# A change to a kernel

A Trainium2 kernel in raw Bass. Each change is traced through the code before it is run; then its result is given, and at the end why.

## The inputs

From the reference program:

~~~python
kernel_name = 'mk_perceiver_d4_seqx_r8_6fdcb4'
~~~

The reference program's inputs, by name, type and shape:

~~~text
x: float32 [16, 64, 128]
ctx_1024: float32 [16, 1601, 128]
mask_BxS2_bf1: bool [16, 1601]
L0_attn_w_qkv: float32 [128, 384]
L0_attn_b_qkv: float32 [384]
L0_attn_w_out: float32 [128, 128]
L0_attn_b_out: float32 [128]
L0_ffn_w_gate: float32 [352, 128]
L0_ffn_w_up: float32 [352, 128]
L0_ffn_w_down: float32 [128, 352]
L1_xattn_Wq: float32 [128, 1024]
L1_xattn_Wk: float32 [128, 1024]
L1_xattn_Wv: float32 [128, 1024]
L1_xattn_Wo: float32 [1024, 128]
L1_xattn_bo: float32 [128]
L1_attn_Wk: float32 [128, 128]
L1_attn_bk: float32 [128]
L1_attn_Wv: float32 [128, 512]
L1_attn_bv: float32 [512]
L1_attn_Wf: float32 [512, 128]
L1_attn_bf: float32 [128]
L1_ffn_gate_w: float32 [8, 128]
L1_ffn_fc1_w: float32 [8, 512, 128]
L1_ffn_fc1_b: float32 [8, 1, 512]
L1_ffn_fc2_w: float32 [8, 512, 128]
L1_ffn_fc2_b: float32 [8, 1, 128]
L2_xattn_w_q: float32 [128, 1024]
L2_xattn_w_k: float32 [128, 1024]
L2_xattn_w_v: float32 [128, 1024]
L2_xattn_w_o: float32 [1024, 128]
L2_attn_weight: float32 [2048, 128]
L2_ffn_w_router: float32 [8, 128]
L2_ffn_b_router: float32 [8]
L2_ffn_w_experts: float32 [8, 128, 128]
L2_ffn_b_experts: float32 [8, 128]
L3_xattn_Wq: float32 [128, 128]
L3_xattn_bq: float32 [128]
L3_xattn_Wk: float32 [128, 128]
L3_xattn_bk: float32 [128]
L3_xattn_Wv: float32 [128, 128]
L3_xattn_bv: float32 [128]
L3_xattn_Wo: float32 [128, 128]
L3_xattn_bo: float32 [128]
L3_attn_w_qkv: float32 [3072, 128]
L3_attn_w_out: float32 [128, 1024]
L3_attn_b_out: float32 [128]
L3_ffn_router_w: float32 [128, 8]
L3_ffn_w1: float32 [8, 128, 128]
L3_ffn_w2: float32 [8, 128, 128]
L3_ffn_shared_gate_up: float32 [128, 256]
L3_ffn_shared_down: float32 [128, 128]
L3_ffn_shared_gate_w: float32 [128, 1]
~~~

## The kernel

This version passes the check below. Parts that the changes do not touch are left out, as marked.

~~~python
from contextlib import ExitStack
import concourse.bass as bass
from concourse import mybir
ALU = mybir.AluOpType
ACT = mybir.ActivationFunctionType
F32 = mybir.dt.float32
F32R = mybir.dt.float32r
I32 = mybir.dt.int32
U8 = mybir.dt.uint8
X = mybir.AxisListType.X
ds = bass.ds
B, S, D = 16, 64, 128
NT = B * S // 128
K = 1601
# ... lines 15 to 21 left out
ONE = 1
SEMS = 72
def settle(eng):
    eng.nop(nofuse=True)
class Link:
    def __init__(self, eng, sem, base=0):
        self.eng, self.sem, self.base, self.n = eng, sem, base, 0
# ... lines 29 to 45 left out
        self.ident = self.keep("ident", [128, 128])
# ... lines 47 to 53 left out
    def sem(self, name):
        self.used += 1
        return self.pool[self.used - 1]
    def credit(self, sems):
        for sem in sems:
# ... lines 59 to 63 left out
        for sem in used:
            self.nc.gpsimd.sem_clear(sem)
        self.credit(used)
    def sb(self, st, name, shape, dt=F32):
        self.n += 1
        return st.enter_context(self.nc.sbuf_tensor(f"{name}_{self.n}", shape, dt))
    def ps(self, st, name, shape, dt=F32):
        self.n += 1
        return st.enter_context(self.nc.psum_tensor(f"{name}_{self.n}", shape, dt))
# ... lines 73 to 78 left out
    loaded, made, filled = c.sem("x_loaded"), c.sem("const_made"), c.sem("const_filled")
    with nc.Block() as block:
        @block.sync
        def _(sp):
            sp.dma_start(c.x[:], c.dram["x"].rearrange("(t b) s d -> (b s) t d", b=2)).then_inc(loaded, 16)
            sp.wait_ge(loaded, 16 + ONE)
# ... lines 85 to 105 left out
        loaded = [c.sem("nat_loaded0"), c.sem("nat_loaded1")]
        turned, copied = c.sem("ctx_turned"), c.sem("ctx_copied")
        stored = [c.sem("trn_stored0"), c.sem("trn_stored1")]
        ctx = c.dram["ctx_1024"]
        with nc.Block() as block:
            def load(sp, b, j):
                n = K // 128
                sp.dma_start(nat[:, j, 0:n, :], ctx[ds(b, 1), 0:n * 128, :].rearrange("b (c p) d -> p (b c) d", p=128)
                             ).then_inc(loaded[j], 16)
                sp.dma_start(nat[0:K - n * 128, j, n, :],
                             ctx[ds(b, 1), n * 128:K, :].rearrange("b p d -> p (b d)")).then_inc(loaded[j], 16)
# ... lines 117 to 167 left out
        loaded, filled = c.sem("loaded"), c.sem("filled")
# ... lines 169 to 181 left out
            def _(pool):
                for out, value in fills:
                    pool.memset(out, value).then_inc(filled, 1)
                if fills:
                    pool.wait_ge(filled, len(fills) + ONE)
# ... lines 187 to 225 left out
            def _(pe):
                for t in range(NT):
                    pe.wait_ge(xn_ready, t + 1 + ONE)
                    pe.transpose(pt[:, t, :], c.xn[:, t, :], c.ident[:]).then_inc(turned, 1)
# ... lines 230 to 236 left out
            def _(pe):
                for n, (out, src) in enumerate(jobs):
                    if n >= 2:
                        pe.wait_ge(copied, n - 1 + ONE)
                    p, f = src.shape
                    pe.transpose(pt[n % 2][0:f, 0:p], src, c.ident[0:p, 0:p]).then_inc(turned, 1)
            @block.vector
            def _(dve):
                for n, (out, src) in enumerate(jobs):
                    p, f = src.shape
                    dve.wait_ge(turned, n + 1 + ONE)
                    dve.tensor_copy(out, pt[n % 2][0:f, 0:p]).then_inc(copied, 1)
                dve.wait_ge(copied, len(jobs) + ONE)
# ... lines 250 to 253 left out
        summed, copied = c.sem("summed"), c.sem("sum_copied")
# ... lines 255 to 266 left out
            def _(dve):
                for n, (out, terms) in enumerate(jobs):
                    p, f = out.shape
                    dve.wait_ge(summed, n + 1 + ONE)
                    dve.tensor_copy(out, pm[n % 2][0:p, 0:f]).then_inc(copied, 1)
                dve.wait_ge(copied, len(jobs) + ONE)
def head_blocks(c, st, lhsT, rhs, out):
    nc = c.nc
    spread = c.sb(st, "spread", [128, H, D])
# ... lines 276 to 278 left out
        def _(dve):
            for h in range(H):
                dve.tensor_scalar(spread[:, h, :], rhs, c.headmask[:, h:h + 1], None, ALU.mult
                                  ).then_inc(spread_done, 1)
            dve.wait_ge(spread_done, H + ONE)
# ... lines 284 to 290 left out
        made, by_dve, by_act = c.sem("bank_made"), c.sem("bank_by_dve"), c.sem("bank_by_act")
# ... lines 292 to 380 left out
def wide_cross_attention(c, wq, wk, wv, wo, bo, scale, masked):
# ... lines 382 to 387 left out
    AHEAD = 2
# ... lines 389 to 435 left out
        psB = c.ps(st, "psB", [128, 512])
# ... lines 437 to 448 left out
        STEPS = range(-AHEAD, UNITS + 1)
# ... lines 450 to 725 left out
def topk_cross_attention(c, N, QT, WkT, bk):
# ... lines 727 to 730 left out
    HALF = (K + 1) // 2
    KP = 2 * HALF
    LOW = -3.0e38
    TOPK = 32
    LISTS = 7
    with ExitStack() as st:
# ... lines 737 to 740 left out
        SS = c.sb(st, "SS", [128, 3, KP])
# ... lines 742 to 745 left out
        top = c.sb(st, "top", [128, 2, TOPK])
# ... lines 747 to 762 left out
        loaded = [c.sem("ctx_loaded0"), c.sem("ctx_loaded1")]
        filled, kp_ready, kt_ready, stat_ready = c.sem("filled"), c.sem("kp_ready"), c.sem("kt_ready"), c.sem("stat_ready")
# ... lines 765 to 1090 left out
        bias = c.sb(st, "biases", [128, 3])
# ... lines 1092 to 1111 left out
        made, summed, done = c.sem("cols_made"), c.sem("bias_summed"), c.sem("bias_done")
# ... lines 1113 to 1123 left out
            def _(pe):
                pe.wait_ge(made, 1 + ONE)
                pe.matmul(pb[:], cols[:], w, start=True, stop=True).then_inc(summed, 1)
# ... lines 1127 to 1130 left out
        summed, done = c.sem("proj_summed"), c.sem("proj_done")
        with nc.Block() as block:
            @block.tensor
            def _(pe):
                for n in range(0, B * S, 512):
                    pe.matmul(pp[:, n:n + 512], w, src[:, n:n + 512], start=True, stop=True).then_inc(summed, 1)
# ... lines 1137 to 1149 left out
    order, flagged = c.sem("mask_order"), c.sem("flagged")
# ... lines 1151 to 1174 left out
def small_attention(c, kind, W, Wq=None, bq=None, Wk=None, bk=None, M=None, scale=1.0, bv_row=None, Wf=None):
# ... lines 1176 to 1179 left out
    with ExitStack() as st:
# ... lines 1181 to 1193 left out
        if kind == "l1":
            G, GT = lanes("G", [128, 512]), lanes("GT", [128, 4, 128])
# ... lines 1196 to 1201 left out
        order = c.sem("order")
# ... lines 1203 to 1210 left out
        if kind in ("l0", "l1"):
# ... lines 1212 to 1488 left out
        bias = c.sb(st, "bias", [128, 3])
# ... lines 1490 to 1539 left out
def route(c, st, Wr, br, weights, cap=None):
    nc = c.nc
    coef = c.sb(st, "coef", [128, NT, E])
    with ExitStack() as s:
# ... lines 1544 to 1551 left out
        ps = c.ps(s, "logits", [128, NT * E])
        pc = c.ps(s, "counts", [128, 4, NT * E])
        made, order, logits, sub, expd = (c.sem(n) for n in ("made", "order", "logits", "sub", "expd"))
        picked, counted, done = c.sem("picked"), c.sem("counted"), c.sem("done")
        with nc.Block() as block:
            @block.gpsimd
            def _(pool):
# ... lines 1559 to 1562 left out
                link(pool.affine_select(out=tri[:], in_=tri[:], compare_op=ALU.is_ge, fill=0.0, base=0,
                                        pattern=[[1, 128]], channel_multiplier=-1))
# ... lines 1565 to 1579 left out
            def _(act):
                act.wait_ge(sub, 1 + ONE)
                act.activation(p[:], p[:], ACT.Exp).then_inc(expd, 1)
# ... lines 1583 to 1628 left out
def add_expert_bias(c, coef, b):
    nc = c.nc
    with ExitStack() as st:
        cT = c.sb(st, "coefT", [E, NT, 128])
        pb = c.ps(st, "pb", [128, NT, 128])
        summed, added = c.sem("bias_summed"), c.sem("bias_added")
# ... lines 1635 to 1637 left out
            def _(pe):
                for t in range(NT):
                    last = pe.matmul(pb[:, t, :], cT[:, t, :], b, start=True, stop=True)
                last.then_inc(summed, 1)
            @block.vector
            def _(dve):
                dve.wait_ge(summed, 1 + ONE)
                dve.tensor_tensor(c.x[:], c.x[:], pb[:], ALU.add).then_inc(added, 1)
                dve.wait_ge(added, 1 + ONE)
def experts(c, coef, w1, w2, C, func, b1=None):
    nc = c.nc
    turn = b1 is not None
    with ExitStack() as st:
# ... lines 1651 to 1656 left out
        psH = c.ps(st, "psH", [128, C, 512])
        psY = c.ps(st, "psY", [128, 2, 512])
        psX = c.ps(st, "psX", [128, 512])
        loaded = [c.sem("w_loaded0"), c.sem("w_loaded1")]
        w1_turned, w1_ready, coef_ready = c.sem("w1_turned"), c.sem("w1_ready"), c.sem("coef_ready")
        h_ready, h_done, y_ready, y_used = (c.sem(n) for n in ("h_ready", "h_done", "y_ready", "y_used"))
        with nc.Block() as block:
            def load(sp, e, j):
                sp.dma_start(w1n[:, j], w1[ds(e, 1)].rearrange("e (c p) d -> p (e c) d", p=128)
                             ).then_inc(loaded[j], 16)
                sp.dma_start(w2n[:, j], w2[ds(e, 1)].rearrange("e (c p) d -> p (e c) d", p=128)
                             ).then_inc(loaded[j], 16)
# ... lines 1669 to 1709 left out
            def _(act):
                with act.Fori(0, E // 2) as i:
                    for k in range(4):
# ... lines 1713 to 1716 left out
                        for q in range(C):
                            act.wait_ge(h_ready, (i * 4 + k) * C + (q + 1) + ONE)
                            act.activation(hT[:, k % 2, q, :], psH[:, q, :], func,
                                           bias=be[:, j, q:q + 1] if turn else 0.0).then_inc(h_done, 1)
# ... lines 1721 to 1767 left out
def stage_l2_ffn(c):
    nc, d = c.nc, c.dram
    with ExitStack() as st:
# ... lines 1771 to 1781 left out
        ps = c.ps(st, "psE", [128, 2, E * D])
        made, used = c.sem("made"), c.sem("used")
# ... lines 1784 to 1803 left out
def stage_l3_ffn(c):
    nc, d = c.nc, c.dram
    with ExitStack() as st:
# ... lines 1807 to 1821 left out
        made, gated, ready, summed, done = (c.sem(n) for n in ("made", "gated", "ready", "summed", "done"))
# ... lines 1823 to 1836 left out
            def _(act):
                act.wait_ge(made, 1 + ONE)
                act.activation(gate[:], psG[:], ACT.Silu).then_inc(gated, 1)
                act.activation(sg[:], psg[:], ACT.Sigmoid).then_inc(gated, 1)
# ... lines 1841 to 1856 left out
    link(dve.scalar_tensor_tensor(out=a, in0=v, scalar=-1.0, in1=v, op0=ALU.mult, op1=ALU.max))
    link(dve.tensor_scalar(q, a, 5.0, 2.0, ALU.is_gt, ALU.mult))
    for mid in (3.5, 2.5):
        link(dve.scalar_tensor_tensor(out=q, in0=a, scalar=mid, in1=q, op0=ALU.is_gt, op1=ALU.add))
    link(dve.tensor_scalar(q, q, 2.0, None, ALU.mult))
    for mid in (1.75, 1.25, 0.75, 0.25):
        link(dve.scalar_tensor_tensor(out=q, in0=a, scalar=mid, in1=q, op0=ALU.is_gt, op1=ALU.add))
# ... lines 1864 to 1866 left out
def stage_l0_ffn(c):
    nc, d = c.nc, c.dram
    I = 352
    IC = [(0, 128), (128, 128), (256, 96)]
    with ExitStack() as st:
# ... lines 1872 to 1886 left out
        def quantize_all(parts):
            order = c.sem("quant_order")
            with nc.Block() as block:
                @block.vector
                def _(dve):
                    link = Link(dve, order)
                    for v in parts:
                        p, n = v.shape[0], v.shape[1]
                        quantize(dve, link, v, a[0:p, 0:n, :], q[0:p, 0:n, :], s[0:p, 0:n, :], r[0:p, 0:n, :])
# ... lines 1896 to 1900 left out
        with ExitStack() as s2:
            pg = c.ps(s2, "pg", [128, 2, 512])
            pu = c.ps(s2, "pu", [128, 2, 512])
            made, silu, used = c.sem("made"), c.sem("silu"), c.sem("used")
            with nc.Block() as block:
                @block.tensor
                def _(pe):
                    for t in range(NT):
# ... lines 1909 to 1911 left out
                        pe.matmul(pu[:, t % 2, 0:I], xqT[:, t, :], wT[:, 1, :], start=True, stop=True
                                  ).then_inc(made, 1)
                @block.scalar
                def _(act):
                    for t in range(NT):
                        act.wait_ge(made, t + 1 + ONE)
                        act.activation(u[:, t, :], pg[:, t % 2, 0:I], ACT.Silu).then_inc(silu, 1)
                @block.vector
                def _(dve):
                    for t in range(NT):
                        dve.wait_ge(silu, t + 1 + ONE)
                        dve.tensor_tensor(h[:, t, :], u[:, t, :], pu[:, t % 2, 0:I], ALU.mult).then_inc(used, 1)
                    dve.wait_ge(used, NT + ONE)
        quantize_all([h[:].rearrange("p t (n b) -> p (t n) b", b=16)])
        turn_all(c, [(hT[0:n, k, t, :], h[:, t, o:o + n]) for k, (o, n) in enumerate(IC) for t in range(NT)])
        py = c.ps(st, "py", [128, NT, D])
        summed, added = c.sem("summed"), c.sem("added")
        with nc.Block() as block:
            @block.tensor
            def _(pe):
                for t in range(NT):
                    for k, (o, n) in enumerate(IC):
                        last = pe.matmul(py[:, t, :], hT[0:n, k, t, :], wdT[0:n, k, :], start=(k == 0), stop=(k == 2))
                last.then_inc(summed, 1)
            @block.vector
            def _(dve):
                dve.wait_ge(summed, 1 + ONE)
                dve.tensor_tensor(c.x[:], c.x[:], py[:], ALU.add).then_inc(added, 1)
                dve.wait_ge(added, 1 + ONE)
BIG = 1.0e30
def stage_l0_xattn(c):
# ... lines 1943 to 1962 stand in the diff
    with ExitStack() as st:
        ctxT = c.sb(st, "ctxT", [128, 2, 2, K])
        ctxsq = c.sb(st, "ctxsq", [128, 2, 2, K])
        xm2 = c.sb(st, "xm2", [128, 2, 128])
        dsq = c.sb(st, "dsq", [128, 2, K])
        dd = c.sb(st, "dd", [128, 2, K])
        sq = c.sb(st, "sq", [128, NT, D])
        bb = c.sb(st, "bb", [128, NT])
# ... lines 1971 to 1974 left out
        loaded = [[c.sem(f"loaded{u}{j}") for j in range(2)] for u in range(2)]
        order, xm2_ready = c.sem("order"), c.sem("xm2")
        sq_ready, made, clamped = signals("sq"), signals("made"), signals("clamped")
        rooted, stored = signals("rooted"), signals("stored")
        with nc.Block() as block:
            def load(sp, p, u):
                for j in range(2):
                    sp.dma_start(ctxT[:, u, j, :], c.ctxT[ds(p * 2 + j, 1)].rearrange("b p k -> p (b k)")
                                 ).then_inc(loaded[u][j], 16)
            @block.sync
            def _(sp):
                load(sp, 0, 0)
                load(sp, 1, 1)
                with sp.Fori(0, NT // 2 - 1) as i:
                    for u in range(2):
                        sp.wait_ge(made[u], i + 1 + ONE)
                        settle(sp)
                        load(sp, i * 2 + (2 + u), u)
            @block.gpsimd
            def _(pool):
                with pool.Fori(0, NT // 2) as i:
                    for u in range(2):
                        pool.wait_ge(made[u], i + ONE)
# ... lines 1998 to 2018 left out
            def _(dve):
                def tokens(p, u):
                    dve.tensor_scalar(xm2[:, u, :], c.xnT[:, ds(p * 128, 128)], -2.0, None, ALU.mult
                                      ).then_inc(xm2_ready, 1)
                def pairs(i, final):
                    link = Link(dve, order, i * 2 + 2)
                    for u in range(2):
                        link(dve.tensor_copy(bcur[:, u:u + 1], bb[:, ds(i * 2 + u, 1)]))
                        dve.wait_ge(rooted[u], i + ONE)
                        dve.wait_ge(made[u], i + 1 + ONE)
# ... lines 2029 to 2036 left out
                link = Link(dve, order)
                link(dve.tensor_tensor(sq[:], c.xn[:], c.xn[:], ALU.mult))
                link(dve.reduce_sum(bb[:], sq[:], axis=X))
# ... lines 2040 to 2043 left out
            def _(act):
                with act.Fori(0, NT // 2) as i:
                    for u in range(2):
                        act.wait_ge(clamped[u], i + 1 + ONE)
                        act.wait_ge(stored[u], i * 16 + ONE)
                        act.activation(dd[:, u, :], dsq[:, u, :], ACT.Sqrt).then_inc(rooted[u], 1)
                        act.wait_ge(rooted[u], i + 1 + ONE)
                        act.dma_start(dist[ds(i * 2 + u, 1)].rearrange("t p k -> p (t k)"), dd[:, u, :]
                                      ).then_inc(stored[u], 16)
                for u in range(2):
                    act.wait_ge(stored[u], 16 * (NT // 2) + ONE)
BLOCKS = 128 // B
ROWS = (K + BLOCKS - 1) // BLOCKS
FROM = [(r * ROWS, min(ROWS, K - r * ROWS)) for r in range(BLOCKS)]
CG = 16
def by_block(pool, link, tile, values):
    link(pool.memset(tile, values[-1]))
# ... lines 2061 to 2337 stand in the diff
    HALF = B * S // 2
    with ExitStack() as st:
        hi = c.sb(st, "hi", [128, B * S])
        lo = c.sb(st, "lo", [128, B * S])
        tmp = c.sb(st, "tmp", [128, HALF])
        row1 = c.sb(st, "row1", [128, len(KC)])
        inside = c.sb(st, "inside", [128, len(KC), B * S])
        ctxN = c.sb(st, "ctxN", [128, RING, len(KC), D])
        sumT = c.sb(st, "sumT", [128, B * S])
        psA = c.ps(st, "psA", [128, 2, 512])
        psX = c.ps(st, "psX", [128, NT, 128])
        ends, made, order = c.sem("ends"), c.sem("made"), c.sem("order")
        loaded = [c.sem(f"loaded{j}") for j in range(RING)]
        summed, copied, turned, done = (c.sem(n) for n in ("summed", "copied", "turned", "done"))
        with nc.Block() as block:
            def load(sp, b, j):
                n = K // 128
                sp.dma_start(ctxN[:, j, 0:n, :], c.dram["ctx_1024"][ds(b, 1), 0:n * 128, :].rearrange(
                    "b (c p) d -> p (b c) d", p=128)).then_inc(loaded[j], 16)
                sp.dma_start(ctxN[0:K - n * 128, j, n, :], c.dram["ctx_1024"][ds(b, 1), n * 128:K, :].rearrange(
                    "b p d -> p (b d)")).then_inc(loaded[j], 16)
            @block.sync
            def _(sp):
                sp.dma_start(hi[:], row_bcast(hi_dram)).then_inc(ends, 16)
                sp.dma_start(lo[:], row_bcast(lo_dram)).then_inc(ends, 16)
                for j in range(RING):
                    load(sp, j, j)
                with sp.Fori(0, B // RING - 1) as i:
                    for j in range(RING):
                        sp.wait_ge(summed, i * RING + (j + 1) + ONE)
                        settle(sp)
                        load(sp, i * RING + (RING + j), j)
            @block.gpsimd
            def _(pool):
                pool.iota(row1[:], pattern=[[128, len(KC)]], base=1, channel_multiplier=1,
                          allow_small_or_imprecise_dtypes=True).then_inc(made, 1)
            @block.vector
            def _(dve):
                link = Link(dve, order)
                dve.wait_ge(made, 1 + ONE)
# ... lines 2378 to 2385 left out
            def _(act):
                with act.Fori(0, NT) as i:
                    for j in range(2):
                        act.wait_ge(summed, i * 2 + (j + 1) + ONE)
                        act.activation(sumT[:, ds(i * 128 + j * S, S)], psA[:, j, 0:S], ACT.Copy).then_inc(copied, 1)
            @block.vector
            def _(dve):
                dve.wait_ge(turned, 1 + ONE)
                dve.tensor_tensor(c.x[:], c.x[:], psX[:], ALU.add).then_inc(done, 1)
                dve.wait_ge(done, 1 + ONE)
# ... lines 2396 to 2415 left out
def perceiver(nc, dram, out):
    with ExitStack() as ctx:
# ... lines 2418 to 2424 left out
        stored = c.sem("out_stored")
        with nc.Block() as block:
            @block.sync
            def _(sp):
                sp.dma_start(out.rearrange("(t b) s d -> (b s) t d", b=2), c.x[:]).then_inc(stored, 16)
                sp.wait_ge(stored, 16 + ONE)
# ... lines 2431 to 2446 left out
~~~

## The check

Each version is built for the chip and then run in the instruction-level simulator with its race detector on. The run must end, and the outputs must be finite and agree with the reference within bounds. A version can fail by a data race, a semaphore race, a deadlock, NaN or inf, wrong values, a read of memory that it has not written, or a refusal by the build. The simulator fills memory that was never written with NaN and refuses most reads of bytes that still belong to an earlier tile.

## Change 1, to the kernel above

~~~diff
--- before.py
+++ after.py
@@ -1943,20 +1943,12 @@
     nc = c.nc
     layernorm(c)
     dist = nc.dram_tensor("dist_scratch", [NT, 128, K], F32, kind="Internal").ap()
-    cost = nc.dram_tensor("cost_scratch", [B, S + 1, K], F32, kind="Internal").ap()
-    step = nc.dram_tensor("step_scratch", [B, S, K], F32, kind="Internal").ap()
     hi_dram = nc.dram_tensor("hi_scratch", [B * S], F32, kind="Internal").ap()
     lo_dram = nc.dram_tensor("lo_scratch", [B * S], F32, kind="Internal").ap()
     distances(c, dist)
     c.end_stage()
-    accumulate_costs(c, dist.rearrange("t (b s) k -> (t b) s k", b=2), cost)
-    with ExitStack() as st:
-        iota1 = c.sb(st, "iota1", [128, K])
-        stays = c.sb(st, "stays", [128, NT, K])
-        choose_steps(c, cost, step, iota1, stays)
-        c.end_stage()
-        trace_back(c, step, iota1, hi_dram)
-        look_up_lows(c, iota1, stays, hi_dram, lo_dram)
+    align(c, dist.rearrange("t (b s) k -> (t b) s k", b=2), hi_dram, lo_dram)
+    c.end_stage()
     add_aligned(c, hi_dram, lo_dram)
 def distances(c, dist):
     nc = c.nc
@@ -2061,277 +2053,250 @@
     for r in range(BLOCKS - 1, 0, -1):
         link(pool.affine_select(out=tile, in_=tile, compare_op=ALU.is_ge, fill=values[r - 1], base=-r * B,
                                 pattern=[[0, 1]], channel_multiplier=1))
-def accumulate_costs(c, dist, cost):
+def align(c, dist, hi_dram, lo_dram):
     nc = c.nc
     STEPS = S + BLOCKS - 1
+    G = 4
+    NB = (STEPS + G - 1) // G
+    LAG = 2 * G
+    DIAGONAL = 0.75
+    MAGIC = 12582912.0
     with ExitStack() as st:
-        dcol = c.sb(st, "dcol", [128, STEPS, ROWS + 1])
-        rcol = c.sb(st, "rcol", [128, STEPS + 1, ROWS + 1])
-        m = c.sb(st, "m", [128, ROWS + 1])
-        next_block = c.sb(st, "next_block", [128, 128])
-        top = c.sb(st, "top", [128, 1])
-        big = c.sb(st, "big", [B, K])
-        psB = c.ps(st, "psB", [128, 1])
-        loaded = [c.sem(f"loaded{g}") for g in range(S // CG)]
-        order, filled, stored, pool_order = (c.sem(n) for n in ("order", "filled", "stored", "pool_order"))
-        scanned, moved = c.sem("scanned"), c.sem("moved")
-        with nc.Block() as block:
-            @block.vector
-            def _(dve):
-                dve.memset(dcol[:, 0:STEPS // 2, :], 0.0).then_inc(filled, 1)
-                dve.memset(rcol[:, 0, :], BIG).then_inc(filled, 1)
-                dve.memset(big[:], BIG).then_inc(filled, 1)
-                dve.memset(next_block[:, 0:B], 0.0).then_inc(filled, 1)
-                dve.tensor_copy(next_block[:, B:128], c.ident[:, 0:128 - B]).then_inc(filled, 1)
-                dve.wait_ge(filled, 5 + ONE)
-                dve.memset(rcol[0:B, 0, 0:1], 0.0).then_inc(filled, 1)
-                dve.wait_ge(filled, 6 + ONE)
-            @block.gpsimd
-            def _(pool):
-                link = Link(pool, pool_order)
-                link(pool.memset(dcol[:, STEPS // 2:STEPS, :], 0.0))
-                by_block(pool, link, top[:], [BIG] + [0.0] * (BLOCKS - 1))
-        with nc.Block() as block:
-            def load(eng, g, r):
-                o, w = FROM[r]
-                eng.dma_start(dcol[r * B:r * B + B, g * CG + r:g * CG + r + CG, 1:1 + w],
-                              dist[:, g * CG:g * CG + CG, o:o + w]).then_inc(loaded[g], 16)
-            def store(eng, g, r):
-                o, w = FROM[r]
-                eng.dma_start(cost[:, 1 + g * CG:1 + g * CG + CG, o:o + w],
-                              rcol[r * B:r * B + B, 1 + g * CG + r:1 + g * CG + r + CG, 1:1 + w]).then_inc(stored, 16)
-            @block.sync
-            def _(sp):
-                for g in range(S // CG):
-                    for r in range(0, BLOCKS, 2):
-                        load(sp, g, r)
-                sp.dma_start(cost[:, 0, :], big[:]).then_inc(stored, 16)
-                for g in range(S // CG):
-                    for r in range(0, BLOCKS, 2):
-                        sp.wait_ge(scanned, (g + 1) * CG + r + ONE)
-                        store(sp, g, r)
-                sp.wait_ge(stored, 16 * (1 + BLOCKS * S // CG) + ONE)
-            @block.scalar
-            def _(act):
-                for g in range(S // CG):
-                    for r in range(1, BLOCKS, 2):
-                        load(act, g, r)
-                for g in range(S // CG):
-                    for r in range(1, BLOCKS, 2):
-                        act.wait_ge(scanned, (g + 1) * CG + r + ONE)
-                        store(act, g, r)
-            @block.tensor
-            def _(pe):
-                for s in range(STEPS):
-                    pe.wait_ge(scanned, s + ONE)
-                    pe.matmul(psB[:], next_block[:],
-                              rcol[:, ds(s, 1), ROWS:ROWS + 1].rearrange("p a k -> p (a k)"),
-                              start=True, stop=True).then_inc(moved, 1)
-            @block.vector
-            def _(dve):
-                def step(s):
-                    link = Link(dve, order, s * 2)
-                    before = rcol[:, ds(s, 1), :].rearrange("p a k -> p (a k)")
-                    link(dve.tensor_tensor(m[:, 1:ROWS + 1], before[:, 0:ROWS], before[:, 1:ROWS + 1], ALU.min))
-                    dve.wait_ge(moved, s + 1 + ONE)
-                    link(dve.tensor_tensor(m[:, 0:1], psB[:], top[:], ALU.add))
-                    dve.tensor_tensor_scan(rcol[:, ds(s + 1, 1), :].rearrange("p a k -> p (a k)"), m[:],
-                                           dcol[:, ds(s, 1), :].rearrange("p a k -> p (a k)"), BIG,
-                                           ALU.min, ALU.add).then_inc(scanned, 1)
-                    dve.wait_ge(scanned, s + 1 + ONE)
-                for g in range(S // CG):
-                    dve.wait_ge(loaded[g], 16 * BLOCKS + ONE)
-                    for s in range(g * CG, g * CG + CG):
-                        step(s)
-                for s in range(S, STEPS):
-                    step(s)
-def choose_steps(c, cost, step, iota1, stays):
-    nc = c.nc
-    with ExitStack() as st:
-        cur = c.sb(st, "cur", [128, 2, K + 1])
-        left = c.sb(st, "left", [128, 2, K + 1])
-        best = c.sb(st, "best", [128, K])
-        slope = c.sb(st, "slope", [128, 2, K])
-        back = c.sb(st, "back", [128, 2, K])
-        stay = c.sb(st, "stay", [128, K])
-        drift = c.sb(st, "drift", [128, 2, K])
-        loaded = [c.sem("loaded0"), c.sem("loaded1")]
-        stored = [c.sem("stored0"), c.sem("stored1")]
-        made, filled, sloped = c.sem("iota_made"), c.sem("filled"), c.sem("sloped")
-        best_ready, back_ready, stay_ready = c.sem("best_ready"), c.sem("back_ready"), c.sem("stay_ready")
-        stays_ready, drift_ready = c.sem("stays_ready"), c.sem("drift_ready")
+        col = c.sb(st, "col", [128, S, ROWS])
+        iota_far = c.sb(st, "iota_far", [128, ROWS])
+        same_batch = c.sb(st, "same_batch", [128, BLOCKS, B])
+        place = c.sb(st, "place", [128, S + 1])
+        with ExitStack() as s2:
+            dcol = c.sb(s2, "dcol", [128, STEPS, ROWS + 1])
+            rows = c.sb(s2, "rows", [128, 2, G + 1, ROWS + 1])
+            m = c.sb(s2, "m", [128, 2, G, ROWS + 1])
+            stay = c.sb(s2, "stay", [128, 2, G, ROWS + 1])
+            slant = c.sb(s2, "slant", [128, G, ROWS + 1])
+            moves = c.sb(s2, "moves", [128, 2, G, ROWS + 1])
+            next_block = c.sb(s2, "next_block", [128, 128])
+            top = c.sb(s2, "top", [128, 1])
+            ps_cost = [c.ps(s2, f"ps_cost{j}", [128, 1]) for j in range(2)]
+            ps_drift = [c.ps(s2, f"ps_drift{j}", [128, 1]) for j in range(2)]
+            loaded = [c.sem(f"loaded{g}") for g in range(S // CG)]
+            filled, pool_order, spread = c.sem("filled"), c.sem("pool_order"), c.sem("batches_spread")
+            scanned, cost_moved, edge_ready = c.sem("scanned"), c.sem("cost_moved"), c.sem("edge_ready")
+            least, row_carried = c.sem("least"), c.sem("row_carried")
+            stay_ready, slant_ready, moves_ready = c.sem("stay_ready"), c.sem("slant_ready"), c.sem("moves_ready")
+            drifted, drift_moved, drift_edge = c.sem("drifted"), c.sem("drift_moved"), c.sem("drift_edge")
+            unskewed = c.sem("unskewed")
+            with nc.Block() as block:
+                @block.vector
+                def _(dve):
+                    dve.memset(dcol[:, 0:STEPS // 2, :], 0.0).then_inc(filled, 1)
+                    dve.memset(rows[:, 0, 0, :], BIG).then_inc(filled, 1)
+                    dve.memset(stay[:, :, :, 0:1], 0.0).then_inc(filled, 1)
+                    dve.memset(next_block[:, 0:B], 0.0).then_inc(filled, 1)
+                    dve.tensor_copy(next_block[:, B:128], c.ident[:, 0:128 - B]).then_inc(filled, 1)
+                    dve.wait_ge(filled, 5 + ONE)
+                    dve.memset(rows[0:B, 0, 0, 0:1], 0.0).then_inc(filled, 1)
+                    dve.memset(col[96:128, :, FROM[-1][1]:ROWS], 0.0).then_inc(filled, 1)
+                    blocks = c.ident[:].rearrange("p (r b) -> p b r", b=B)
+                    dve.reduce_sum(same_batch[:, 0, :], blocks, axis=X).then_inc(spread, 1)
+                    dve.wait_ge(spread, 1 + ONE)
+                    for r in range(1, BLOCKS):
+                        dve.tensor_copy(same_batch[:, r, :], same_batch[:, 0, :]).then_inc(spread, 1)
+                    dve.wait_ge(spread, BLOCKS + ONE)
+                    dve.wait_ge(filled, 7 + ONE)
+                @block.gpsimd
+                def _(pool):
+                    link = Link(pool, pool_order)
+                    link(pool.memset(dcol[:, STEPS // 2:STEPS, :], 0.0))
+                    link(pool.iota(iota_far[:], pattern=[[1, ROWS]], base=1, channel_multiplier=0,
+                                   allow_small_or_imprecise_dtypes=True))
+                    link(pool.tensor_scalar(iota_far[:], iota_far[:], MAGIC, None, ALU.add))
+                    by_block(pool, link, top[:], [BIG] + [0.0] * (BLOCKS - 1))
+                    by_block(pool, link, place[:, S:S + 1], [MAGIC + K - r * ROWS for r in range(BLOCKS)])
+            with nc.Block() as block:
+                def load(eng, g, r):
+                    o, w = FROM[r]
+                    eng.dma_start(dcol[r * B:r * B + B, g * CG + r:g * CG + r + CG, 1:1 + w],
+                                  dist[:, g * CG:g * CG + CG, o:o + w]).then_inc(loaded[g], 16)
+                def rows_of(k):
+                    return min(G, STEPS - k * G)
+                def batch(s):
+                    return s // G % 2, s % G
+                @block.sync
+                def _(sp):
+                    for g in range(S // CG):
+                        for r in range(0, BLOCKS, 2):
+                            load(sp, g, r)
+                    for g in range(S // CG):
+                        for r in range(BLOCKS):
+                            o, w = FROM[r]
+                            sp.wait_ge(drifted, g * CG + r + CG + ONE)
+                            sp.dma_start(col[r * B:r * B + B, g * CG:g * CG + CG, 0:w],
+                                         dcol[r * B:r * B + B, g * CG + r:g * CG + r + CG, 1:1 + w]
+                                         ).then_inc(unskewed, 16)
+                    sp.wait_ge(unskewed, 16 * BLOCKS * S // CG + ONE)
+                @block.tensor
+                def _(pe):
+                    def move_cost(s):
+                        j, n = batch(s)
+                        pe.wait_ge(scanned, s + ONE)
+                        if s >= 2:
+                            pe.wait_ge(edge_ready, s - 1 + ONE)
+                        pe.matmul(ps_cost[s % 2][:], next_block[:], rows[:, j, n, ROWS:ROWS + 1],
+                                  start=True, stop=True).then_inc(cost_moved, 1)
+                    def move_drift(s):
+                        pe.wait_ge(drifted, s + ONE)
+                        if s >= 3:
+                            pe.wait_ge(drift_edge, s - 1 + ONE)
+                        pe.matmul(ps_drift[s % 2][:], next_block[:], dcol[:, s - 1, ROWS:ROWS + 1],
+                                  start=True, stop=True).then_inc(drift_moved, 1)
+                    for s in range(STEPS + LAG):
+                        if s < STEPS:
+                            if s % G == 0 and s:
+                                pe.wait_ge(row_carried, s // G + ONE)
+                            move_cost(s)
+                        if s - LAG >= 1:
+                            move_drift(s - LAG)
+                @block.scalar
+                def _(act):
+                    for g in range(S // CG):
+                        for r in range(1, BLOCKS, 2):
+                            load(act, g, r)
+                    def set_edge(s):
+                        j, n = batch(s)
+                        act.wait_ge(cost_moved, s + 1 + ONE)
+                        if s >= 2 * G:
+                            act.wait_ge(stay_ready, s // G - 1 + ONE)
+                        act.activation(m[:, j, n, 0:1], ps_cost[s % 2][:], ACT.Identity, bias=top[:]
+                                       ).then_inc(edge_ready, 1)
+                    def carry_row(k):
+                        act.wait_ge(scanned, k * G + ONE)
+                        if k >= 2:
+                            act.wait_ge(slant_ready, k - 1 + ONE)
+                        act.activation(rows[:, k % 2, 0, :], rows[:, 1 - k % 2, G, :], ACT.Copy).then_inc(row_carried, 1)
+                    def set_drift_edge(s):
+                        j, n = batch(s)
+                        if s == 0:
+                            act.wait_ge(moves_ready, 1 + ONE)
+                            act.activation(moves[:, 0, 0, 0:1], top[:], ACT.Copy, scale=0.0).then_inc(drift_edge, 1)
+                        else:
+                            act.wait_ge(drift_moved, s + ONE)
+                            act.wait_ge(moves_ready, s // G + 1 + ONE)
+                            act.activation(moves[:, j, n, 0:1], ps_drift[s % 2][:], ACT.Copy).then_inc(drift_edge, 1)
+                    for s in range(STEPS + LAG):
+                        if s < STEPS:
+                            if s % G == 0 and s:
+                                carry_row(s // G)
+                            set_edge(s)
+                        if s >= LAG:
+                            set_drift_edge(s - LAG)
+                @block.vector
+                def _(dve):
+                    def nearer(s):
+                        j, n = batch(s)
+                        dve.wait_ge(scanned, s + ONE)
+                        if s % G == 0 and s:
+                            dve.wait_ge(row_carried, s // G + ONE)
+                        if s >= 2 * G:
+                            dve.wait_ge(stay_ready, s // G - 1 + ONE)
+                        dve.tensor_tensor(m[:, j, n, 1:ROWS + 1], rows[:, j, n, 0:ROWS], rows[:, j, n, 1:ROWS + 1],
+                                          ALU.min).then_inc(least, 1)
+                    def scan_cost(s):
+                        j, n = batch(s)
+                        dve.wait_ge(least, s + 1 + ONE)
+                        dve.wait_ge(edge_ready, s + 1 + ONE)
+                        if s % CG == 0 and s < S:
+                            dve.wait_ge(loaded[s // CG], 16 * BLOCKS + ONE)
+                        dve.tensor_tensor_scan(rows[:, j, n + 1, :], m[:, j, n, :], dcol[:, s, :], BIG,
+                                               ALU.min, ALU.add).then_inc(scanned, 1)
+                    def find_stays(k):
+                        j, w = k % 2, rows_of(k)
+                        dve.wait_ge(scanned, k * G + w + ONE)
+                        if k >= 2:
+                            dve.wait_ge(drifted, (k - 1) * G + ONE)
+                        dve.tensor_tensor(stay[:, j, 0:w, 1:ROWS + 1], rows[:, j, 1:w + 1, 0:ROWS],
+                                          m[:, j, 0:w, 1:ROWS + 1], ALU.is_lt).then_inc(stay_ready, 1)
+                    def find_slants(k):
+                        j, w = k % 2, rows_of(k)
+                        if k:
+                            dve.wait_ge(moves_ready, k + ONE)
+                        dve.tensor_tensor(slant[:, 0:w, 1:ROWS + 1], rows[:, j, 0:w, 0:ROWS], rows[:, j, 0:w, 1:ROWS + 1],
+                                          ALU.is_le).then_inc(slant_ready, 1)
+                    def find_moves(k):
+                        j, w = k % 2, rows_of(k)
+                        dve.wait_ge(stay_ready, k + 1 + ONE)
+                        dve.wait_ge(slant_ready, k + 1 + ONE)
+                        dve.scalar_tensor_tensor(out=moves[:, j, 0:w, 1:ROWS + 1], in0=slant[:, 0:w, 1:ROWS + 1],
+                                                 scalar=DIAGONAL, in1=stay[:, j, 0:w, 1:ROWS + 1], op0=ALU.mult,
+                                                 op1=ALU.max).then_inc(moves_ready, 1)
+                    def scan_drift(s):
+                        j, n = batch(s)
+                        dve.wait_ge(drift_edge, s + 1 + ONE)
+                        dve.wait_ge(moves_ready, s // G + 1 + ONE)
+                        dve.wait_ge(scanned, s + 1 + ONE)
+                        dve.tensor_tensor_scan(dcol[:, s, :], stay[:, j, n, :], moves[:, j, n, :], 0.0,
+                                               ALU.mult, ALU.add).then_inc(drifted, 1)
+                    for s in range(NB * G + LAG):
+                        if s < STEPS:
+                            nearer(s)
+                        k, part = s // G - 1, s % G
+                        if 0 <= k < NB:
+                            if part == 0:
+                                find_stays(k)
+                            elif part == 1:
+                                find_slants(k)
+                            elif part == 2:
+                                find_moves(k)
+                        if 0 <= s - LAG < STEPS:
+                            scan_drift(s - LAG)
+                        if s < STEPS:
+                            scan_cost(s)
+                    dve.wait_ge(drifted, STEPS + ONE)
+        junk = c.sb(st, "junk", [128, ROWS])
+        part = c.sb(st, "part", [128, 1])
+        taken = c.sb(st, "taken", [128, S])
+        hi = c.sb(st, "hi", [128, S])
+        lo = c.sb(st, "lo", [128, S])
+        ps_taken = [c.ps(st, f"ps_taken{j}", [128, 1]) for j in range(4)]
+        found, summed, placed, kept = c.sem("found"), c.sem("summed"), c.sem("placed"), c.sem("kept")
+        order, stored = c.sem("order"), c.sem("ends_stored")
         with nc.Block() as block:
             @block.sync
             def _(sp):
-                def load(t):
-                    j = t % 2
-                    if t >= 2:
-                        sp.wait_ge(sloped, t - 1 + ONE)
-                        sp.wait_ge(back_ready, t - 1 + ONE)
-                    for b in range(2):
-                        r = slice(b * S, b * S + S)
-                        sp.dma_start(cur[r, j, 1:K + 1], cost[t * 2 + b, 1:S + 1, :]).then_inc(loaded[j], 16)
-                        sp.dma_start(left[r, j, 1:K + 1], cost[t * 2 + b, 0:S, :]).then_inc(loaded[j], 16)
-                for t in range(NT):
-                    load(t)
-            @block.gpsimd
-            def _(pool):
-                pool.iota(iota1[:], pattern=[[1, K]], base=1, channel_multiplier=0,
-                          allow_small_or_imprecise_dtypes=True).then_inc(made, 1)
-                pool.wait_ge(filled, 2 + ONE)
-                for t in range(NT):
-                    j = t % 2
-                    pool.wait_ge(loaded[j], 64 * (t // 2 + 1) + ONE)
-                    if t >= 2:
-                        pool.wait_ge(stay_ready, t - 1 + ONE)
-                    pool.tensor_tensor(slope[:, j, :], cur[:, j, 0:K], left[:, j, 0:K], ALU.subtract
-                                       ).then_inc(sloped, 1)
-            @block.vector
-            def _(dve):
-                def nearest(t):
-                    j = t % 2
-                    dve.wait_ge(loaded[j], 64 * (t // 2 + 1) + ONE)
-                    if t:
-                        dve.wait_ge(back_ready, t + ONE)
-                    dve.tensor_tensor(best[:], cur[:, j, 0:K], left[:, j, 0:K], ALU.min).then_inc(best_ready, 1)
-                def go_back(t):
-                    j = t % 2
-                    dve.wait_ge(best_ready, t + 1 + ONE)
-                    if t >= 2:
-                        dve.wait_ge(drift_ready, t - 1 + ONE)
-                    dve.tensor_tensor(back[:, j, :], best[:], left[:, j, 1:K + 1], ALU.is_le).then_inc(back_ready, 1)
-                def go_on(t):
-                    j = t % 2
-                    dve.wait_ge(back_ready, t + 1 + ONE)
-                    dve.wait_ge(sloped, t + 1 + ONE)
-                    if t:
-                        dve.wait_ge(drift_ready, t + ONE)
-                    dve.scalar_tensor_tensor(out=stay[:], in0=slope[:, j, :], scalar=0.0, in1=back[:, j, :],
-                                             op0=ALU.is_lt, op1=ALU.mult).then_inc(stay_ready, 1)
-                def count_stays(t):
-                    dve.wait_ge(stay_ready, t + 1 + ONE)
-                    dve.tensor_tensor_scan(stays[:, t, :], stay[:], stay[:], 0.0, ALU.mult, ALU.add
-                                           ).then_inc(stays_ready, 1)
-                def count_drift(t):
-                    j = t % 2
-                    if t >= 2:
-                        dve.wait_ge(stored[j], 16 * (t // 2) + ONE)
-                    dve.tensor_tensor_scan(drift[:, j, :], stay[:], back[:, j, :], 0.0, ALU.mult, ALU.add
-                                           ).then_inc(drift_ready, 1)
-                dve.memset(cur[:, :, 0:1], BIG).then_inc(filled, 1)
-                dve.memset(left[:, :, 0:1], BIG).then_inc(filled, 1)
-                dve.wait_ge(filled, 2 + ONE)
-                nearest(0)
-                go_back(0)
-                for t in range(NT):
-                    go_on(t)
-                    if t + 1 < NT:
-                        nearest(t + 1)
-                    count_stays(t)
-                    if t + 1 < NT:
-                        go_back(t + 1)
-                    count_drift(t)
-                dve.wait_ge(stays_ready, NT + ONE)
-                dve.wait_ge(made, 1 + ONE)
-            @block.scalar
-            def _(act):
-                for t in range(NT):
-                    act.wait_ge(drift_ready, t + 1 + ONE)
-                    act.dma_start(step[2 * t:2 * t + 2].rearrange("b s k -> (b s) k"), drift[:, t % 2, :]
-                                  ).then_inc(stored[t % 2], 16)
-                for j in range(2):
-                    act.wait_ge(stored[j], 16 * (NT // 2) + ONE)
-def trace_back(c, step, iota1, hi_dram):
-    nc = c.nc
-    with ExitStack() as st:
-        col = c.sb(st, "col", [128, S, ROWS])
-        junk = c.sb(st, "junk", [128, ROWS])
-        part = c.sb(st, "part", [128, 1])
-        same_batch = c.sb(st, "same_batch", [128, BLOCKS, B])
-        before = c.sb(st, "before", [128, 1])
-        hi = c.sb(st, "hi", [128, S + 1])
-        psH = c.ps(st, "psH", [128, 1])
-        loaded = [c.sem(f"loaded{g}") for g in range(S // CG)]
-        found, summed, set_, stored = c.sem("found"), c.sem("summed"), c.sem("hi_set"), c.sem("hi_stored")
-        filled, pool_order = c.sem("filled"), c.sem("pool_order")
-        with nc.Block() as block:
-            @block.gpsimd
-            def _(pool):
-                link = Link(pool, pool_order)
-                by_block(pool, link, before[:], [float(-r * ROWS) for r in range(BLOCKS)])
-            @block.vector
-            def _(dve):
-                dve.memset(col[96:128, :, FROM[-1][1]:ROWS], 0.0).then_inc(filled, 1)
-                blocks = c.ident[:].rearrange("p (r b) -> p b r", b=B)
-                dve.reduce_sum(same_batch[:, 0, :], blocks, axis=X).then_inc(filled, 1)
-                dve.wait_ge(filled, 2 + ONE)
-                for r in range(1, BLOCKS):
-                    dve.tensor_copy(same_batch[:, r, :], same_batch[:, 0, :]).then_inc(filled, 1)
-                dve.wait_ge(filled, 1 + BLOCKS + ONE)
-        with nc.Block() as block:
-            def load(eng, g, r):
-                o, w = FROM[r]
-                eng.dma_start(col[r * B:r * B + B, g * CG:g * CG + CG, 0:w],
-                              step[:, g * CG:g * CG + CG, o:o + w]).then_inc(loaded[g], 16)
-            @block.sync
-            def _(sp):
-                for g in reversed(range(S // CG)):
-                    for r in range(0, BLOCKS, 2):
-                        load(sp, g, r)
-                sp.wait_ge(set_, S + 1 + ONE)
-                sp.dma_start(hi_dram.rearrange("(b s) -> b s", b=B), hi[0:B, 1:S + 1]).then_inc(stored, 16)
-                sp.wait_ge(stored, 16 + ONE)
-            @block.scalar
-            def _(act):
-                for g in reversed(range(S // CG)):
-                    for r in range(1, BLOCKS, 2):
-                        load(act, g, r)
+                sp.wait_ge(order, 4 + ONE)
+                sp.dma_start(hi_dram.rearrange("(b s) -> b s", b=B), hi[0:B, :]).then_inc(stored, 16)
+                sp.dma_start(lo_dram.rearrange("(b s) -> b s", b=B), lo[0:B, :]).then_inc(stored, 16)
+                sp.wait_ge(stored, 32 + ONE)
             @block.tensor
             def _(pe):
                 for n in range(S):
                     pe.wait_ge(found, n + 1 + ONE)
-                    pe.matmul(psH[:], same_batch[:].rearrange("p r b -> p (r b)"), part[:],
+                    if n >= 4:
+                        pe.wait_ge(kept, n - 3 + ONE)
+                    pe.matmul(ps_taken[n % 4][:], same_batch[:].rearrange("p r b -> p (r b)"), part[:],
                               start=True, stop=True).then_inc(summed, 1)
+            @block.scalar
+            def _(act):
+                for n in range(S):
+                    act.wait_ge(summed, n + 1 + ONE)
+                    act.activation(taken[:, S - 1 - n:S - n], ps_taken[n % 4][:], ACT.Copy).then_inc(kept, 1)
             @block.vector
             def _(dve):
-                dve.tensor_scalar(hi[:, S:S + 1], before[:], float(K), None, ALU.add).then_inc(set_, 1)
-                dve.wait_ge(set_, 1 + ONE)
-                for g in range(S // CG):
-                    dve.wait_ge(loaded[S // CG - 1 - g], 16 * BLOCKS + ONE)
-                    for n in range(g * CG, g * CG + CG):
-                        place = n * -1 + S
-                        dve.scalar_tensor_tensor(out=junk[:], in0=iota1[:, 0:ROWS], scalar=hi[:, ds(place, 1)],
-                                                 in1=col[:, ds(place - 1, 1), :].rearrange("p a k -> p (a k)"),
-                                                 op0=ALU.is_equal, op1=ALU.mult, accum_out=part[:]
-                                                 ).then_inc(found, 1)
-                        dve.wait_ge(summed, n + 1 + ONE)
-                        dve.tensor_tensor(hi[:, ds(place - 1, 1)], hi[:, ds(place, 1)], psH[:], ALU.subtract
-                                          ).then_inc(set_, 1)
-                        dve.wait_ge(set_, n + 2 + ONE)
-def look_up_lows(c, iota1, stays, hi_dram, lo_dram):
-    nc = c.nc
-    with ExitStack() as st:
-        hi = c.sb(st, "hi", [128, NT])
-        lo = c.sb(st, "lo", [128, NT])
-        junk = c.sb(st, "junk", [128, K])
-        loaded, order, stored = c.sem("loaded"), c.sem("order"), c.sem("stored")
-        with nc.Block() as block:
-            @block.sync
-            def _(sp):
-                with nc.allow_non_contiguous_dma(reason="1024 single numbers"):
-                    sp.dma_start(hi[:], hi_dram.rearrange("(t p) -> p t", p=128)).then_inc(loaded, 16)
-                    sp.wait_ge(order, NT + 1 + ONE)
-                    sp.dma_start(lo_dram.rearrange("(t p) -> p t", p=128), lo[:]).then_inc(stored, 16)
-                    sp.wait_ge(stored, 16 + ONE)
-            @block.vector
-            def _(dve):
+                for n in range(S):
+                    at = S - n
+                    if n:
+                        dve.wait_ge(placed, n + ONE)
+                    dve.scalar_tensor_tensor(out=junk[:], in0=iota_far[:], scalar=place[:, at:at + 1],
+                                             in1=col[:, at - 1, :], op0=ALU.is_equal, op1=ALU.mult,
+                                             accum_out=part[:]).then_inc(found, 1)
+                    dve.wait_ge(summed, n + 1 + ONE)
+                    dve.tensor_tensor(place[:, at - 1:at], place[:, at:at + 1], ps_taken[n % 4][:], ALU.subtract
+                                      ).then_inc(placed, 1)
+                dve.wait_ge(placed, S + ONE)
+                dve.wait_ge(kept, S + ONE)
                 link = Link(dve, order)
-                dve.wait_ge(loaded, 16 + ONE)
-                for t in range(NT):
-                    link(dve.scalar_tensor_tensor(out=junk[:], in0=iota1[:], scalar=hi[:, t:t + 1],
-                                                  in1=stays[:, t, :], op0=ALU.is_equal, op1=ALU.mult,
-                                                  accum_out=lo[:, t:t + 1]))
-                link(dve.tensor_tensor(lo[:], hi[:], lo[:], ALU.subtract))
+                link(dve.tensor_scalar(hi[:], place[:, 1:S + 1], -MAGIC, None, ALU.add))
+                link(dve.tensor_scalar(lo[:], taken[:], -DIAGONAL / 2, None, ALU.add))
+                link(dve.tensor_tensor(lo[:], place[:, 1:S + 1], lo[:], ALU.subtract))
+                link(dve.tensor_scalar(lo[:], lo[:], -MAGIC, None, ALU.add))
 def add_aligned(c, hi_dram, lo_dram):
     nc = c.nc
     RING = 4
~~~

### Trace

1. The diff.
- Hunk 1: drops `cost`, `step`, `iota1`, `stays` and one inner `end_stage`; calls `align`, then `c.end_stage()`.
- Hunk 2, set-up block: new `col`, `iota_far`, `same_batch`, `place`, `dcol`, `rows`, `m`, `stay`, `slant`, `moves`; PSUM `ps_cost[2]`, `ps_drift[2]`.
- Hunk 2, scan block: cost and drift scans fused; `dcol` overwritten by drift, then copied by DMA to `col`.
- Hunk 2, trace-back block: `ps_taken[4]`, a new ScalarE reader, `taken`, `hi`, `lo`, MAGIC rounding.

2. Constants and space. BLOCKS=8, ROWS=201, last block width 194, STEPS=71, NB=18, LAG=8. Per partition: `col` 51456 B, `dcol` 57368, `rows` 8080, `m`, `stay`, `moves` 6464 each, `slant` 3232, about 142 KB in all. The kept tensors are left out; the removed `col`+`stays`+`iota1` were 109 KB. Semaphores: 20 in the scan part plus 6 makes 26, against SEMS=72. PSUM: four tiles, freed, then four more.

3. Set-up. `filled` reaches 5 before `rows[0:B,0,0,0:1]` overwrites the BIG fill; the final wait is 7. `spread` counts 1+7=8=BLOCKS. The memset `col[96:128,:,194:201]` also covers block 6, whose DMA of width 201 comes in the next block and overwrites it. VectorE and GpSimd fill disjoint halves of `dcol` (0:35, 35:71). GpSimd operands are all SBUF. `Link.__call__` is left out.

4. Cost path. `move_cost(0)` reads `rows[:,0,0,201]`, set to BIG. `set_edge(s)` waits `cost_moved` s+1; `move_cost(s)` reuses the bank after `edge_ready` s-1, i.e. `set_edge(s-2)`. At s=4: `carry_row(1)` waits `scanned` 4, copies `rows[:,0,4]` to `rows[:,1,0]`; PE and `nearer(4)` wait `row_carried` 1. `carry_row(2)` overwrites `rows[:,0,0]` after `slant_ready` 1 (iteration 5); `nearer(0)` and `move_cost(0)` are behind `scanned` 8. `scan_cost(8)` overwrites `rows[:,0,1]`, read by `find_stays(0)` and `find_slants(0)`: `nearer(8)` waited `stay_ready` 1, and `find_moves(0)` waited `slant_ready` 1 earlier on VectorE. `scan_cost(11)` overwrites `rows[:,0,4]`, read by `carry_row(1)`, long covered by `row_carried`. `m` reuse is closed by `stay_ready` s//4-1 on both engines.

5. Drift path. `find_stays(2)` at iteration 12 overwrites `stay[:,0]` and waits `drifted` 4; `scan_drift(3)` was issued at iteration 11. `find_moves(2)` overwrites `moves[:,0,:,1:]` after that same wait. `set_drift_edge(8)` writes `moves[:,0,0,0]` after `drift_moved` 8, behind `drifted` 8. `move_drift` starts at s=1, so `drift_moved` reaches s after `move_drift(s)`, matching the wait. Bank reuse at s=3 waits `drift_edge` 2, which is `set_drift_edge(1)`, the reader of `ps_drift[1]`. `scan_drift(s)` overwrites `dcol[:,s]` after `scanned` s+1, and later loads do not reach it: load g writes steps 16g+r upward, needed by `scan_cost(16g)` first. Last batch k=17 has w=3: `scanned` 71. Unskew g=3, r=7 waits `drifted` 71, the full count.

6. A cycle? Iteration 8, VectorE order: `nearer(8)`, `find_stays(1)`, `scan_drift(0)`, `scan_cost(8)`. `scan_drift(0)` needs `drift_edge` 1. ScalarE order: `carry_row(2)` (`scanned` 8, `slant_ready` 1), `set_edge(8)` (`cost_moved` 9, `stay_ready` 1), `set_drift_edge(0)` (`moves_ready` 1, iteration 6). None needs `scan_cost(8)`. Iteration 12: `set_drift_edge(4)` needs `drift_moved` 4 (`drifted` 4, iteration 11) and `moves_ready` 2 (iteration 10). Iteration 78: `scan_drift(70)` needs `moves_ready` 18, from iteration 74; PE and ScalarE run to s=78. Every wait is met.

7. Values. New stay: `cur[k-1] < min(left[k-1], left[k])`. Old stay: `cur[k-1] < left[k-1]` and `cur[k-1] <= left[k]`; these differ only on ties. Moves is 1 for a stay, 0.75 for a diagonal, 0 otherwise. The drift is run length plus 0.75 or 0, carried over blocks through column 0, where stay is 0. `place` sits near 1.5·2^23, spacing 1, so subtracting r+0.75 rounds to r+1, the old drift. For `lo`: taken−0.375 is r+0.375 or r−0.375, both rounding to r stays.

8. Is `place` global or local? The fill is `MAGIC + K - r * ROWS` for block r, compared with `iota_far`, which holds MAGIC + 1..201, so it is local. `hi[0:B]` and `lo[0:B]` are block 0, where r=0 and local equals global. The old `hi` was stored the same way from `before + K`. Values stay finite: costs reach about `BIG`, drift at most K.

9. Trace-back, PE against readers. Matmul n writes `ps_taken[n%4]` after `kept` n-3 (ScalarE copy n-4) and `found` n+1, which follows `placed` n (VectorE subtract n-1). `part` is rewritten at n+1 after VectorE's `summed` n+1 wait. `order` counts 4 links, and the store waits 4; `stored` ends at 32.

10. Trace-back, reader against reader. ScalarE: `act.wait_ge(summed, n + 1 + ONE)`, then `act.activation(taken[...], ps_taken[n % 4][:], ACT.Copy)`. VectorE: `dve.wait_ge(summed, n + 1 + ONE)`, then `tensor_tensor(..., ps_taken[n % 4][:], ALU.subtract)`. At n=0 both are released by `summed` reaching 2 and read `ps_taken0`, all 128 partitions, the same bytes. Does any wait stand between them? VectorE waits `kept` only after the loop; ScalarE never waits `placed`. The same holds at n=31 and n=63. The Trainium skill, "PSUM — Partial Sum Buffer", states that two engines on one bank and quadrant at once collide, reads against reads included, that this was measured for a ScalarE read with a VectorE read, and that colliding readers get wrong data. The removed `trace_back` had only VectorE reading `psH`. In the scan block ScalarE is the only reader of `ps_cost` and `ps_drift`, so this pair is the one place with two readers. The two accesses are unordered on all 64 trips.

11. New operands. `Identity` with `bias=top[:]` reads PSUM and an SBUF pointer; the Copy with `scale=0.0` reads finite `top` and gives 0. The VectorE subtract has one PSUM input. Two-input VectorE ops all start at partition 0. The unskew DMA is SBUF to SBUF with partitions in dim 0.

12. Weighing. The fused scan closes on counts, order and values, apart from ties. The unordered ScalarE and VectorE reads of `ps_taken[n % 4]` exist on every schedule from n=0. The forecast is a PSUM bank conflict reported there. The doubt is whether the detector counts two reads as a conflict; if it does not, the version should pass.

Verdict before the run: it fails with a data race (chance of passing: 36 in 100).

### Result

The version failed with a data race.

~~~text
PsumBankConflict: PSUM bank conflict (core 0): Activation READ(ps_taken0_43) and the earlier DVE READ(ps_taken0_43) both use PSUM bank 0, partitions 0-31, and nothing orders them: the earlier instruction is DVE instruction #400 and engine Activation is only synchronized with DVE instructions through #399.
Prior Instruction I-3219 : DVE TensorTensor wait:S[stage_sem_b_20]>=2 out=[dt.float32@place_25_set+63:[[65, 128], [1, 1]]] in=[dt.float32@place_25_set+64:[[65, 128], [1, 1]], dt.float32@ps_taken0_43_set:[[1, 128], [1, 1]]] op=AluOpType.subtract  update:S[stage_sem_b_21]++1
Current Instruction I-3088 : ACT Activation wait:S[stage_sem_b_20]>=2 out=[dt.float32@taken_40_set+63:[[64, 128], [1, 1]]] in=[dt.float32@ps_taken0_43_set:[[1, 128], [1, 1]], 0, 1, 0] func=ActivationFunctionType.Copy  update:S[stage_sem_b_22]++1
~~~

## Trying a fix

Step 10 found it: DVE I-3219, the subtract writing `place` column 63, and Activation I-3088, the copy writing `taken` column 63, both wait for S[stage_sem_b_20]>=2 and read `ps_taken0_43` at n=0. The copy must also wait for that subtract's `placed` count.

~~~diff
--- before.py
+++ after.py
@@ -2278,4 +2278,5 @@
                 for n in range(S):
                     act.wait_ge(summed, n + 1 + ONE)
+                    act.wait_ge(placed, n + 1 + ONE)
                     act.activation(taken[:, S - 1 - n:S - n], ps_taken[n % 4][:], ACT.Copy).then_inc(kept, 1)
             @block.vector
~~~

Copy n now follows subtract n, and matmul n+4 follows copy n through `kept`, so each use of a bank is ordered. No cycle arises: subtract n needs `summed` n+1, whose matmul needs only `kept` n-3. Each later `placed` increment follows the earlier one through VectorE's own wait. No semaphore or space is added. What remains is a fault hidden behind the first, such as wrong values from ties or rounding; a pass is likely. Chance of passing: 86 in 100.

The patched version passed the check.

The pass confirms that ordering the copy after the subtract removes the reported conflict, and that the check finds no second fault behind it; the patched version was not run on a chip. It cures the fault and gives up only the overlap of the two reads. The forecast's "needs only `kept` n-3" is false: that matmul also waits for `found` n+1, which needs `placed` n. There is still no cycle.

## Why change 1 failed

The rule that decides the case is in the Trainium skill, "PSUM — Partial Sum Buffer": two engines on one bank and quadrant at once collide, reads against reads included. The removed `trace_back` had no such pair of readers, because only VectorE read `psH`.

On a chip the run would go wrong if the reads overlap: that skill page reports error status 1004 and wrong data for colliding readers (not run here).

The trace in hindsight. The forecast of a data race was right, and step 10 decided it. Step 2 is false in one count: "20 in the scan part plus 6 makes 26"; the scan part has 4 `loaded` plus 15 others, 19, so the total is 25. The result settles step 12's doubt: the detector counts two unordered reads of one bank and quadrant by different engines as a conflict. The patched version differs by one wait and passed, so any tie differences of step 7 stayed within the check's bounds. Step 2's space comparison rested on kept tensors that are left out; step 3 and the `order` count in step 9 rested on the left-out `Link.__call__`.

To carry over. When a change makes a second engine access a PSUM bank and quadrant that another engine also accesses, check that semaphores order the two accesses against each other, even when both are reads; a wait on the matmul that both readers share does not order them against each other.
